# A change to a kernel

A Trainium2 kernel in raw Bass. Each change is traced through the code before it is run; then its result is given, and at the end why.

## The inputs

From the reference program:

~~~python
kernel_name = 'mk_gnn_preln_d2_gnn_r32_a3cde5'
~~~

The reference program's inputs, by name, type and shape:

~~~text
x: float32 [3125, 128]
src: int32 [100000]
dst: int32 [100000]
edge_weight: float32 [100000]
L0_gnn_ln1_g: float32 [128]
L0_gnn_ln1_b: float32 [128]
L0_gnn_W_head: float32 [128, 128]
L0_gnn_W_tail: float32 [128, 128]
L0_gnn_W_ent: float32 [128, 128]
L0_gnn_attn: float32 [1, 8, 16]
L0_gnn_ln2_g: float32 [128]
L0_gnn_ln2_b: float32 [128]
L0_gnn_W_ff1: float32 [512, 128]
L0_gnn_b_ff1: float32 [512]
L0_gnn_W_ff2: float32 [128, 512]
L0_gnn_b_ff2: float32 [128]
L1_gnn_W0: float32 [128, 128]
L1_gnn_b0: float32 [128]
L1_gnn_W1: float32 [128, 128]
L1_gnn_b1: float32 [128]
L1_gnn_W2: float32 [128, 128]
L1_gnn_b2: float32 [128]
~~~

## The kernel

This version passes the check below. Parts that the changes do not touch are left out, as marked.

~~~python
from contextlib import ExitStack
import concourse.bass as bass
from concourse import mybir
F32 = mybir.dt.float32
BF16 = mybir.dt.bfloat16
I32 = mybir.dt.int32
ALU = mybir.AluOpType
ACT = mybir.ActivationFunctionType
AX = mybir.AxisListType
P = 128
N_NODES = 3125
N_EDGES = 100000
F = 128
BN = 125
NB = N_NODES // BN
HEADS, HD = 8, 16
D_FF = 4 * F
FFC = D_FF // P
HOPS, ALPHA, SLOPE, EPS = 5, 0.15, 0.2, 1e-5
LAYERS = 3
TILES = -(-N_EDGES // P)
CHUNKS = 16
ITEM_COUNT = N_EDGES // P + NB
G = 4
SLOTS = 4
PER_ITER = G * SLOTS
ITEMS = -(-ITEM_COUNT // PER_ITER) * PER_ITER
ITERS = ITEMS // PER_ITER
GROUPS = ITERS * SLOTS
CI = ITEMS // CHUNKS
L = CI * P
GB = -(-GROUPS // P)
KB = -(-ITEMS // P)
BANK = 512
BPB = BANK // F
BANKS = -(-NB // BPB)
BIG = 1e30
PAD_ITEMS = ITEMS - ITEM_COUNT
FULL_ITERS = ITERS - PAD_ITEMS
assert PAD_ITEMS < CI and CI == ITERS
AHEAD = SLOTS - 1
TABLES = HOPS - 1
WN = 5
WINDOWS = N_NODES // WN
WPB = BN // WN
WIN_ITEM_COUNT = N_EDGES // P + WINDOWS
BG = 2
BUILD_HOPS = HOPS - 1
KW = -(-WIN_ITEM_COUNT // P)
WIN_ITEMS = KW * P
BUILD_ITERS = WIN_ITEMS // (BUILD_HOPS * SLOTS * BG)
CELL = NB * WN
ROW = P
WIN_SPARE = SLOTS * BG
RING = 5
assert FULL_ITERS < BUILD_ITERS < ITERS
assert WINDOWS * WN == N_NODES and WPB * WN == BN and BUILD_ITERS * BUILD_HOPS * SLOTS * BG == WIN_ITEMS
NEXT_BANK = (5, 6, 5, 6, 7)
assert NB % RING == 0 and len(NEXT_BANK) == RING
KEY = 32
assert KEY > NB
ROUND = 1.5 * 2.0 ** 23
PROJ = [(q // 2 * BANKS + q % 2 * BPB, min(NB, q // 2 * BANKS + (BPB if q % 2 == 0 else BANKS))) for q in range(7)]
assert PROJ[0][0] == 0 and PROJ[-1][1] == NB and all(p[1] == q[0] for p, q in zip(PROJ, PROJ[1:])) and 2 * BPB - 1 == BANKS
SCANS = 4
EXP_PARTS = 3
RADIX_BITS = 6
RADIX = 1 << RADIX_BITS
SORT_PASSES = 2
assert N_NODES + BN < RADIX ** SORT_PASSES
W_SUMS = (NB + 1) * F
MASKS = 9
assert PER_ITER == CHUNKS and ITEMS % CHUNKS == 0 and CHUNKS * HEADS == P and NB * BN == N_NODES
assert W_SUMS + NB + 1 <= BANKS * BANK and BANKS < 8
def bank_buckets(k):
    return k * BPB, min(NB, (k + 1) * BPB)
PARTS = ((0, (BANKS + 1) // 2), ((BANKS + 1) // 2, BANKS))
def part_buckets(part):
    return part[0] * BPB, min(NB, part[1] * BPB)
def gnn_stack(nc, a, out):
    ctx = ExitStack()
    with ctx:
        def sb(name, shape, dt=F32):
            return ctx.enter_context(nc.sbuf_tensor(name, shape, dt))
        def sem(name):
            return ctx.enter_context(nc.semaphore(name))
        def dram(name, shape, dt=F32):
            return nc.dram_tensor(name, shape, dt, kind="Internal").ap()
# ... lines 89 to 91 left out
        FIELDS = ("src", "dst", "edge_weight")
# ... lines 93 to 101 left out
        ps = ctx.enter_context(nc.psum_tensor("ps", [P, 8 * BANK], F32))
        def bank(k, n=BANK):
            return ps[:, k * BANK:k * BANK + n]
        small = bank(7)
# ... lines 106 to 116 left out
        iota_bn = iota_p[:, 0:BN]
# ... lines 118 to 155 left out
        U = sb("U", [P, 3 * L])
# ... lines 157 to 159 left out
        KEY_MAIN = L - P
# ... lines 161 to 163 left out
        def part(n):
            at[0] += n
            assert at[0] <= 3 * L
            return U[:, at[0] - n:at[0]]
# ... lines 168 to 190 left out
        row_f = [ga_flat[:, TILES + k * KB * P:TILES + (k + 1) * KB * P].rearrange("p (k e) -> p k e", e=P) for k in range(3)]
        assert 3 * KB * P <= NB * F and TILES + 3 * KB * P <= SLOTS * G * 2 * F
        sort_at = [0]
        def sort_part(*shape):
            n = shape[0] if len(shape) == 1 else shape[0] * shape[1]
            sort_at[0] += n
            assert sort_at[0] <= 2 * NB * F
            v = U[:, sort_at[0] - n:sort_at[0]]
            return v if len(shape) == 1 else v.rearrange("p (t c) -> p t c", c=shape[1])
        edges = sort_part(TILES, 4)
        s_raw = sort_part(TILES)
# ... lines 202 to 215 left out
        win_tmp = [U[:, 3 * WIN_ITEMS + k * WINDOWS:3 * WIN_ITEMS + (k + 1) * WINDOWS] for k in range(3)]
        assert 4 * WIN_ITEMS <= 2 * NB * F and 3 * WIN_ITEMS + 3 * WINDOWS <= 2 * NB * F and 3 * F + 2 * D_FF <= WIN_ITEMS
        cols_at = 2 * NB * F
        assert 4 * WIN_ITEMS <= (NB + 1) * F + NB * BN
        win_p, win_b, win_dd, win_same = (U[:, cols_at + k * WIN_ITEMS:cols_at + (k + 1) * WIN_ITEMS] for k in range(4))
        win_w = raw
        wrow = na.rearrange("p b f -> p (b f)")[:, 0:WIN_ITEMS]
        wtmp = na.rearrange("p b f -> p (b f)")[0:1, WIN_ITEMS:2 * WIN_ITEMS]
        gap_f = gap[:].bitcast(F32)
        gap_at = [0]
        def gap_part(s_, j, n):
            gap_at[0] += s_ * j * n
            return gap_f[:, gap_at[0] - s_ * j * n:gap_at[0]].rearrange("p (s j n) -> p s j n", s=s_, j=j)
        hot_p = gap_part(2, BG, P)
        prod = gap_part(2, BG, CELL)
        win_acc = gap_part(SLOTS, BG, ROW)
        hot_bk = gap_part(2, BG, NB)
        hot_d = gap_part(2, BG, WN)
        spare0 = gap_part(1, 1, WIN_SPARE)[0:1, 0, 0, :]
        dinv_row = gap_f[:, 0:N_NODES]
        wide = WPB * ROW
        ex_flat = ex_it[:].rearrange("p i h -> p (i h)")
        ring = [ex_flat[:, 0:wide], ex_flat[:, wide:2 * wide], fe_a[:].rearrange("p b f -> p (b f)")[:, 0:wide],
                x_sb.rearrange("p b f -> p (b f)")[:, 0:wide], ga_flat[:, 0:wide]]
        def cells_of(u):
            return ring[u][0:BN].rearrange("p (w n) -> p w n", n=ROW)[:, :, 0:CELL].rearrange(
                "p w (b d) -> p w b d", b=NB)
        turned_q = hot_flat[:, 0:RING * BN].rearrange("p (u n) -> p u n", n=BN)
        win_counted = sem("win_counted")
        win_summed = sem("win_summed")
        win_known = sem("win_known")
        win_rows_in = sem("win_rows_in")
        win_rows_ready = sem("win_rows_ready")
        win_turned = sem("win_turned")
        win_cols = sem("win_cols")
        win_out = sem("win_out")
        wrow_in = sem("wrow_in")
        cols_in = sem("cols_in")
        targets_ready = sem("targets_ready")
        pool_link = sem("pool_link")
        prod_ready = sem("prod_ready")
        cell_sums = sem("cell_sums")
        acc_ready = sem("acc_ready")
        acc_out = [sem(f"acc_out{k}") for k in range(SLOTS)]
        build_link = sem("build_link")
        hops_done = sem("hops_done")
        sum_link = sem("sum_link")
        dinv_ready = sem("dinv_ready")
        dinv_out = sem("dinv_out")
        dinv_in = sem("dinv_in")
        adj_in = [sem(f"adj_in{u}") for u in range(RING)]
        loops_in = sem("loops_in")
        conv_done = sem("conv_done")
        conv_scaled = sem("conv_scaled")
        conv_out = sem("conv_out")
        next_done = sem("next_done")
        next_out = sem("next_out")
        consts_in = sem("consts_in")
        dst_in = sem("dst_in")
        x_in = sem("x_in")
# ... lines 276 to 359 left out
        def staged_before(s):
            return GROUPS + AHEAD + (s - 1) * GROUPS
        def got_at(s, r, k, r0):
            if k < SLOTS - 1:
                return r * (16 * G) + 16 * G * (ITERS * s + 1)
            skipped = PAD_ITEMS * s
            if r0 < FULL_ITERS:
                return r * (16 * G) + 16 * (G * (ITERS * s + 1) - skipped)
            return r * (16 * (G - 1)) + 16 * (G * ITERS * s - skipped + FULL_ITERS + G - 1)
        def cut(*at):
            return list(zip(at[:-1], at[1:]))
        def msgs_before(s):
            return GROUPS + 1 + 2 * s * GROUPS
        def item_of(r, k, ahead=0):
            return r * PER_ITER + (k + ahead) * G
        def win_item(s, r, k, j=0):
            return r * (SLOTS * BG) + ((s - 1) * BUILD_ITERS * SLOTS * BG + k * BG + j)
        def steps_before(s):
            return (s - 1) * BUILD_ITERS * SLOTS
        WIN_COUNT_AT, WIN_GATHER_AT, WIN_ROWS_AT, WIN_TURN_AT, WIN_OUT_AT = 8, 14, 22, 26, 31
        KEY_LOAD_AT, KEY_AT, KEY_AT2 = 33, 36, 39
        WHY_BOUNDED = "a count of the NB bounds at or below the item"
        WHY_WINDOWS = "a window or a spare row after them"
        def buckets_of(pe, i):
            _, b = nc.values_load_multi_w_load_instructions(bucket_row[0:1, bass.ds(i, G)], engines=(pe.engine,),
                                                            min_val=0, max_val=NB,
                                                            skip_runtime_bounds_check_because=WHY_BOUNDED)
            return b
        def proj_view(q, col):
            k, n = q % 2 * BPB, PROJ[q][1] - PROJ[q][0]
            return ps[0:BN, k * BANK:(k + n) * BANK].rearrange("p (k n) -> p k n", n=BANK)[:, :, col * F:(col + 1) * F]
        def turned_rows(v):
            return ps[:, (4, 6, 0)[v] * BANK:(4, 6, 0)[v] * BANK + KB * P]
        def nodes_of(table):
            return table.rearrange("(b p) f -> p b f", p=BN)
        LOADS = 3 + 3 + LAYERS + 6 + LAYERS
        block = ctx.enter_context(nc.Block())
        @block.sync
        def _(sp):
            in_rows = {n: a[n][0:TILES * P].rearrange("(p t) -> p t", p=P) for n in FIELDS}
            sp.dma_start(dst_all, in_rows["dst"]).then_inc(dst_in, 16)
            sp.dma_start(dst_next, a["dst"][1:TILES * P + 1].rearrange("(p t) -> p t", p=P)).then_inc(dst_in, 16)
            for k, n in enumerate(FIELDS):
                of = a[n] if n != "edge_weight" else a[n].bitcast(I32)
                sp.dma_start(srt[:, k, :], of[0:TILES * P].rearrange("(t e) -> t e", e=P)).then_inc(edges_copied, 16)
            sp.dma_start(h0[0:BN], nodes_of(a["x"])).then_inc(x_in, 16)
# ... lines 406 to 414 left out
            loads += [(b_gcn[:, k:k + 1], a[f"L1_gnn_b{k}"].rearrange("(p o) -> p o", o=1)) for k in range(LAYERS)]
            assert len(loads) == LOADS
            for to, of in loads:
                sp.dma_start(to, of, allow_slow_non_contiguous=True).then_inc(consts_in, 16)
# ... lines 419 to 442 left out
            for n in range(steps):
                sp.dma_start(item_key_d.rearrange("c (k n) e -> n c k e", n=steps)[n],
                             row_f[1][n * CHUNKS:(n + 1) * CHUNKS]).then_inc(key_out, 16)
            sp.sem_inc(stored[SLOTS - 1], 16)
            sp.wait_ge(table_ready, 1)
            sp.dma_start(nodes_of(tab_he[:, 0:F]), na[0:BN]).then_inc(table_out, 16)
            sp.dma_start(nodes_of(tab_he[:, F:2 * F]), x_sb[0:BN]).then_inc(table_out, 16)
            for r0, r1 in cut(0, WIN_OUT_AT, KEY_LOAD_AT, FULL_ITERS, ITERS):
                if r0 == WIN_OUT_AT:
                    sp.wait_ge(win_known, 1)
# ... lines 453 to 458 left out
                if r0 == KEY_LOAD_AT:
                    sp.wait_ge(key_out, 16 * steps)
                    sp.wait_ge(win_out, 64)
                    for c in range(CHUNKS):
# ... lines 463 to 465 left out
                        sp.dma_start(key_last[c * HEADS:(c + 1) * HEADS, :],
                                     own[KEY_MAIN:L].partition_broadcast(HEADS)).then_inc(key_in, 16)
                with sp.Fori(r0, r1) as r:
                    for k in range(SLOTS):
                        sp.wait_ge(got[k], got_at(0, r, k, r0))
                        sp.dma_start(edge_fe[:, bass.ds(item_of(r, k), G), :],
                                     ga_wide[:, k, :, F:2 * F]).then_inc(stored[k], 16)
            sp.wait_ge(shares_ready, EXP_PARTS)
            for k in range(SLOTS):
                sp.wait_ge(stored[k], 16 * (ITERS + (k == SLOTS - 1)))
            with sp.Fori(0, ITERS) as r:
                for k in range(SLOTS):
                    sp.wait_ge(groups_done, r * SLOTS + (k + 1))
                    sp.dma_start(ga[:, k], edge_fe[:, bass.ds(item_of(r, k), G), :]).then_inc(loaded[k], 16)
            for k in range(SLOTS):
                sp.sem_inc(acc_out[k], 16 * BG)
            sp.wait_ge(targets_ready, 1)
            for n in range(HOPS):
                if n:
                    with sp.Fori(0, BUILD_ITERS) as r:
                        for k in range(SLOTS):
                            _, to = nc.values_load_multi_w_load_instructions(
                                target[0:1, bass.ds(win_item(n, r, k), BG)], engines=(sp.engine,), min_val=0,
                                max_val=WINDOWS + WIN_SPARE - 1, skip_runtime_bounds_check_because=WHY_WINDOWS)
                            sp.wait_ge(acc_ready, r * SLOTS + (steps_before(n) + k + 2))
                            for j in range(BG):
                                sp.dma_start(adj[:, bass.ds(to[j], 1), :].rearrange("p w c -> p (w c)"),
                                             win_acc[:, k, j, :]).then_inc(acc_out[k], 16)
                if n < HOPS - 1:
                    for k in range(BANKS):
                        b0, b1 = bank_buckets(k)
                        sp.wait_ge(sums_out, n * BANKS + k + 1)
                        sp.dma_start(nodes_of(tab_f)[:, b0:b1], na[0:BN, b0:b1]).then_inc(table_out, 16)
            for k in range(SLOTS):
                sp.wait_ge(acc_out[k], 16 * BG * (BUILD_HOPS * BUILD_ITERS + 1))
            sp.wait_ge(dinv_ready, 1)
            sp.dma_start(dinv_d.rearrange("(b p) -> p b", p=BN), dinv[0:BN],
                         allow_slow_non_contiguous=True).then_inc(dinv_out, 16)
            buckets_d = adj[:, 0:WINDOWS, :].rearrange("p (q w) c -> p q (w c)", q=NB)
            def load_bucket(u, q):
                sp.dma_start(ring[u], buckets_d[:, bass.ds(q, 1), :].rearrange("p q c -> p (q c)")
                             ).then_inc(adj_in[u], 16)
            sp.wait_ge(hops_done, 1)
# ... lines 509 to 516 left out
            for n in range(LAYERS):
                last = n == LAYERS - 1
                if not last:
                    passes = [(0, NB // RING - 1, RING), (NB // RING - 1, NB // RING, RING - NB)]
                else:
                    passes = [(0, NB // RING - 1, RING)]
                for r0, r1, ahead in passes:
                    with sp.Fori(r0, r1) as r:
                        for u in range(RING):
                            sp.wait_ge(conv_done, r * RING + (n * NB + u + 1))
# ... lines 527 to 534 left out
        def _(pool):
# ... lines 536 to 571 left out
            for k in range(KB):
                pool.indirect_dma_start(row_all[:, k, :], None, tiles,
                                        bass.IndirectOffsetOnAxis(ap=item_t[:, k:k + 1], axis=0)).then_inc(rows_in, 16)
            def gather_pass(before, table, to, r0=0, r1=ITERS):
                with pool.Fori(r0, r1) as r:
                    for k in range(SLOTS):
                        pool.wait_ge(staged, r * SLOTS + (before + k + 1))
                        pool.sem_inc(begun, 1)
                        for j in range(G - (k == SLOTS - 1 and r0 >= FULL_ITERS)):
                            pool.indirect_dma_start(
                                to[:, k, j, :], None, table,
                                bass.IndirectOffsetOnAxis(ap=stage[:, k, j:j + 1], axis=0)).then_inc(got[k], 16)
# ... lines 584 to 591 left out
            links = [0]
            def chain(ins):
                links[0] += 1
                ins.then_inc(pool_link, 1)
                pool.wait_ge(pool_link, links[0])
            g = nc.gpsimd
# ... lines 598 to 619 left out
        def _(act):
            def std(n, part=(0, BANKS)):
                c0, c1 = part_buckets(part)
                act.wait_ge(var_ready, n)
                nc.scalar.activation(stat[0:BN, 2, c0:c1], stat[0:BN, 1, c0:c1], ACT.Sqrt).then_inc(std_ready, 1)
            def turn_out(n, part):
                for k in range(*part):
                    b0, b1 = bank_buckets(k)
                    act.wait_ge(turned, n * BANKS + k + 1)
                    nc.scalar.copy(hT[:, b0 * BN:b1 * BN], bank(k, (b1 - b0) * BN)).then_inc(turned_out, 1)
            def stage_group(r, k, ahead=0):
                to = (k + ahead) % SLOTS
                nc.scalar.copy(stage[:, to, :], src_it[:, bass.ds(item_of(r, k, ahead), G)]).then_inc(staged, 1)
            def stage_pass(s):
                with act.Fori(0, ITERS) as r:
                    for k in range(SLOTS):
                        act.wait_ge(groups_done, r * SLOTS + (s * GROUPS + k + 1))
                        stage_group(r, k)
# ... lines 638 to 653 left out
            nc.scalar.copy(item_deg.rearrange("p k n g -> p k (n g)"), ps[:, 0:GB * BANK].rearrange(
                "p (k n) -> p k n", n=BANK)[:, :, 0:BN * G]).then_inc(item_degs_out, 1)
            act.wait_ge(logs_ready, 1)
            nc.scalar.activation(log_deg[0:BN], log_deg[0:BN], ACT.Ln).then_inc(logs_ready, 1)
            def score_groups(r0, r1):
                with act.Fori(r0, r1) as r:
                    for k in range(SLOTS):
                        act.wait_ge(hot_turned, r * SLOTS + (k + 1))
                        nc.scalar.copy(hot_t[:, k % 2], bank(k % 2)[0:BN].rearrange("p (g e) -> p g e", g=G)
                                       ).then_inc(hot_t_out, 1)
                        act.wait_ge(scores_done, r * SLOTS + (SLOTS + k))
                        act.wait_ge(stored[(k + AHEAD) % SLOTS], r * 16 + 16)
                        stage_group(r, k, AHEAD)
# ... lines 667 to 719 left out
            for n in range(LAYERS):
                with act.Fori(0, NB // RING) as r:
                    for u in range(RING):
                        act.wait_ge(conv_scaled, r * RING + (n * NB + u + 1))
                        nc.scalar.activation(turned_q[:, u, :], turned_q[:, u, :],
                                             ACT.Relu if n < LAYERS - 1 else ACT.Identity,
                                             bias=b_gcn[:, n:n + 1]).then_inc(conv_out, 1)
        @block.tensor
        def _(pe):
            def clear(banks):
                for k in banks:
                    nc.tensor.matmul(bank(k), zeros[:, 0:P], zeros[:], start=True, stop=False, skip_group_check=True)
            def sum_pass(s):
                for r0, r1 in ((0, BUILD_ITERS), (BUILD_ITERS, ITERS)) if s else ((0, ITERS),):
                    sum_groups(s, r0, r1, s > 0 and r0 == 0)
            def sum_groups(s, r0, r1, building):
                with pe.Fori(r0, r1) as r:
                    for k in range(SLOTS):
                        if building:
                            pe.wait_ge(prod_ready, r * SLOTS + (steps_before(s) + k + 1))
                            pe.wait_ge(acc_ready, r * SLOTS + (steps_before(s) + k + 1))
                            for j in range(BG):
                                mm = nc.tensor.matmul(ps[:, 7 * BANK + j * CELL:7 * BANK + (j + 1) * CELL],
                                                      hot_p[:, k % 2, j, :], prod[:, k % 2, j, :],
                                                      start=True, stop=True)
                            mm.then_inc(cell_sums, 1)
                        buckets = buckets_of(pe, item_of(r, k))
                        pe.wait_ge(msgs_ready, r * (2 * SLOTS) + (msgs_before(s) + 2 * (k + 1)))
                        for j, b in enumerate(buckets):
                            if s == 1:
                                nc.tensor.matmul(ps[0:BN, bass.ds(b + W_SUMS, 1)], hot[:, k, j, :],
                                                 w_it[:, bass.ds(r * PER_ITER + (k * G + j), 1)],
                                                 start=False, stop=False, skip_group_check=True)
                            mm = nc.tensor.matmul(ps[0:BN, bass.ds(b * F, F)], hot[:, k, j, :], ga[:, k, j, :],
                                                  start=False, stop=False, skip_group_check=True)
                        mm.then_inc(groups_done, 1)
            def turn(n, rows_, part):
                pe.wait_ge(h_ready, len(PARTS) * n + PARTS.index(part) + 1)
                for k in range(*part):
                    b0, b1 = bank_buckets(k)
                    for b in range(b0, b1):
                        t = nc.tensor.transpose(bank(k)[:, (b - b0) * BN:(b - b0 + 1) * BN], rows_[0:BN, b, :],
                                                ident[0:BN, 0:BN])
                    t.then_inc(turned, 1)
            pe.sem_inc(groups_done, SLOTS)
            pe.sem_inc(hots_used, SLOTS)
            pe.wait_ge(masks_set, MASKS)
            pe.wait_ge(zeros_set, 3)
# ... lines 768 to 801 left out
            for q, (b0, b1) in enumerate(PROJ):
# ... lines 803 to 805 left out
                for b in range(b0, b1):
                    mm = nc.tensor.matmul(bank(q % 2 * BPB + b - b0, 3 * F)[0:BN], hT[:, b * BN:(b + 1) * BN], w_qkv[:],
                                          start=True, stop=True)
                mm.then_inc(proj_done, 1)
            pe.wait_ge(proj_out, 2 * len(PROJ))
            pe.wait_ge(tails_out, 2 * len(PROJ))
# ... lines 812 to 823 left out
            for k in range(GB * G):
                mm = nc.tensor.matmul(small[0:BN, 0:NB], item_deg[:, k // G, :, k % G], grp_hot[:, k, :],
                                      start=(k == 0), stop=(k == GB * G - 1))
            mm.then_inc(degs_ready, 1)
            pe.wait_ge(scaled, 1)
            pe.wait_ge(bucket_in, 16)
            def score_groups(r0, r1):
                with pe.Fori(r0, r1) as r:
                    for k in range(SLOTS):
# ... lines 833 to 839 left out
                        for j, b in enumerate(buckets):
                            mm = nc.tensor.matmul(bank(2 + k % 2)[:, j * F:(j + 1) * F], hot_t[:, k % 2, j, :],
                                                  nb_pad[0:BN, bass.ds(b, 1), :].rearrange("p b f -> p (b f)"),
                                                  start=True, stop=True)
                        mm.then_inc(tails_ready, 1)
            score_groups(0, WIN_COUNT_AT)
            pe.wait_ge(win_counted, 1)
# ... lines 847 to 893 left out
            for part_ in PARTS:
# ... lines 895 to 898 left out
                for q in range(*part_):
# ... lines 900 to 909 left out
                    for b in range(b0, b1):
                        for c in range(FFC):
                            mm = nc.tensor.matmul(bank(4 + q % 2)[0:BN, (b - b0) * F:(b - b0 + 1) * F],
                                                  ffa[:, c, (b - b0) * BN:(b - b0 + 1) * BN], ff2_t[:, c, :],
                                                  start=(c == 0), stop=(c == FFC - 1))
                    mm.then_inc(ff2_done, 1)
            for part_ in PARTS:
                turn(2, na, part_)
            for k in range(BANKS):
                pe.wait_ge(turned_out, 2 * BANKS + k + 1)
                b0, b1 = bank_buckets(k)
                for b in range(b0, b1):
                    mm = nc.tensor.matmul(bank(k)[0:BN, (b - b0) * F:(b - b0 + 1) * F],
                                          hT[:, b * BN:(b + 1) * BN], w_gcn[:, 0, :], start=True, stop=True)
                mm.then_inc(gcn_done, 1)
            pe.wait_ge(table_ready, 1 + BANKS)
            def next_product(n, r, u):
                pe.wait_ge(conv_out, r * RING + (n * NB + u + 1))
                if n or u >= 2:
                    pe.wait_ge(next_out, r * RING + (n * NB + u - 1))
                nc.tensor.matmul(bank(NEXT_BANK[u], F)[0:BN], turned_q[:, u, :],
                                 w_gcn[:, n + 1, :] if n < LAYERS - 1 else ident[:],
                                 start=True, stop=True).then_inc(next_done, 1)
            for n in range(LAYERS):
# ... lines 934 to 936 left out
                with pe.Fori(0, NB // RING) as r:
                    for u in range(RING):
                        pe.wait_ge(loops_in, r * RING + (n * NB + u + 1))
                        cells = cells_of(u)
                        for b in range(NB):
                            mm = nc.tensor.matmul(bank(u, BN).rearrange("p (w d) -> p w d", d=WN), rows_[0:BN, b, :],
                                                  cells[:, :, b, :], start=(b == 0), stop=(b == NB - 1))
                        mm.then_inc(conv_done, 1)
                        if u:
                            next_product(n, r, u - 1)
                    next_product(n, r, RING - 1)
        @block.vector
        def _(dve):
            count = [0]
            def link(ins):
                count[0] += 1
                ins.then_inc(dve_link, 1)
                dve.wait_ge(dve_link, count[0])
            v = nc.vector
            def tt(to, x, y, op):
                link(v.tensor_tensor(to, x, y, op))
# ... lines 958 to 964 left out
                tt(scratch, to, to, ALU.mult)
                link(v.tensor_reduce(inv, scratch, AX.X, ALU.add))
                v.tensor_scalar(var, inv, 1.0 / F, EPS, ALU.mult, ALU.add).then_inc(var_ready, 1)
                dve.wait_ge(std_ready, n)
                link(v.reciprocal(inv, dev))
                tt(to, to, over_f(inv), ALU.mult)
            def over_f(x):
                return x.unsqueeze(2).to_broadcast([BN, x.shape[1], F])
            def over_nodes(k, n=NB):
                return rowvec[0:BN, k:k + 1, :].to_broadcast([BN, n, F])
            def onehots(to, r, k, ahead=0):
                return v.tensor_tensor(to[:, (k + ahead) % SLOTS],
                                       dloc[:, bass.ds(item_of(r, k, ahead), G)].unsqueeze(2).to_broadcast([P, G, BN]),
                                       iota_bn.unsqueeze(1).to_broadcast([P, G, BN]), ALU.is_equal)
            def message_pass(s):
                for r0, r1 in cut(0, FULL_ITERS, BUILD_ITERS, ITERS) if s else cut(0, ITERS):
                    message_groups(s, r0, r1, s > 0 and r0 < BUILD_ITERS)
                dve.wait_ge(groups_done, SLOTS + (s + 1) * GROUPS)
            def build_factors(s, r, k):
                i = win_item(s, r, k)
                v.tensor_tensor(hot_p[:, k % 2], win_p[:, bass.ds(i, BG)].unsqueeze(2).to_broadcast([P, BG, P]),
                                iota_p[:].unsqueeze(1).to_broadcast([P, BG, P]), ALU.is_equal)
                v.tensor_tensor(hot_bk[:, k % 2], win_b[:, bass.ds(i, BG)].unsqueeze(2).to_broadcast([P, BG, NB]),
                                iota_bn[:, 0:NB].unsqueeze(1).to_broadcast([P, BG, NB]),
                                ALU.is_equal).then_inc(build_link, 1)
                for j in range(BG):
                    v.tensor_scalar(hot_d[:, k % 2, j, :], iota_bn[:, 0:WN], win_dd[:, bass.ds(win_item(s, r, k, j), 1)],
                                    win_w[:, bass.ds(win_item(s, r, k, j), 1)], ALU.is_equal,
                                    ALU.mult).then_inc(build_link, 1)
                dve.wait_ge(build_link, r * (SLOTS * (BG + 1)) + (steps_before(s) + k + 1) * (BG + 1))
                v.tensor_tensor(prod[:, k % 2].rearrange("p j (b d) -> p j b d", d=WN),
                                hot_bk[:, k % 2].unsqueeze(3).to_broadcast([P, BG, NB, WN]),
                                hot_d[:, k % 2].unsqueeze(2).to_broadcast([P, BG, NB, WN]),
                                ALU.mult).then_inc(prod_ready, 1)
            def build_sums(s, r, k):
                dve.wait_ge(cell_sums, r * SLOTS + (steps_before(s) + k + 1))
                dve.wait_ge(acc_out[k], r * (16 * BG) + 16 * BG * ((s - 1) * BUILD_ITERS + 1))
                for j in range(BG):
                    before = win_acc[:, k, j - 1, 0:CELL] if j else win_acc[:, (k - 1) % SLOTS, BG - 1, 0:CELL]
                    ins = v.scalar_tensor_tensor(
                        out=win_acc[:, k, j, 0:CELL], in0=before,
                        scalar=win_same[:, bass.ds(win_item(s, r, k, j), 1)],
                        in1=ps[:, 7 * BANK + j * CELL:7 * BANK + (j + 1) * CELL], op0=ALU.mult, op1=ALU.add)
                    if j < BG - 1:
                        ins.then_inc(sum_link, 1)
                        dve.wait_ge(sum_link, r * (SLOTS * (BG - 1)) + ((steps_before(s) + k) * (BG - 1) + j + 1))
                ins.then_inc(acc_ready, 1)
                dve.wait_ge(acc_ready, r * SLOTS + (steps_before(s) + k + 2))
            def message_groups(s, r0, r1, building):
                with dve.Fori(r0, r1) as r:
                    for k in range(SLOTS):
                        if building:
                            build_factors(s, r, k)
                        if s == 0:
                            dve.wait_ge(loaded[k], r * 16 + 16)
                        else:
                            dve.wait_ge(got[k], got_at(s, r, k, r0))
                        onehots(hot, r, k).then_inc(msgs_ready, 1)
                        i = item_of(r, k)
                        rows_ = ga[:, k].rearrange("p g (h d) -> p (g h) d", h=HEADS)
                        by = ex_it[:, bass.ds(i, G), :].rearrange("p g h -> p (g h)").unsqueeze(2).to_broadcast(
                            [P, G * HEADS, HD])
                        v.tensor_tensor(rows_, rows_, by, ALU.mult).then_inc(msgs_ready, 1)
                        if building:
                            build_sums(s, r, k)
            def sort_edges():
                sort_count = [0]
                def chain(ins):
                    sort_count[0] += 1
                    ins.then_inc(sort_link, 1)
                    dve.wait_ge(sort_link, sort_count[0])
                dve.wait_ge(sort_in, 32)
                chain(v.memset(edges, 0.0))
                chain(v.tensor_copy(edges[:, :, 0], s_raw.bitcast(I32)))
                chain(v.tensor_copy(edges[:, :, 1], dst_allf))
                chain(v.tensor_copy(edges[:, :, 2], s_digit))
                dve.wait_ge(sort_masks, 3)
                for n in range(SORT_PASSES):
                    if n:
                        dve.wait_ge(sort_in, 32 + 16 * n)
                    chain(v.tensor_copy(s_raw.bitcast(I32), edges[:, :, 1]))
                    chain(v.tensor_scalar(s_raw.bitcast(I32), s_raw.bitcast(I32), *(
                        (RADIX - 1, None, ALU.bitwise_and) if n == 0 else (RADIX_BITS, None, ALU.arith_shift_right))))
                    chain(v.tensor_copy(s_digit, s_raw.bitcast(I32)))
                    for d in range(RADIX):
                        chain(v.tensor_scalar(s_raw, s_digit, float(d), 0.0, ALU.is_lt, ALU.add,
                                              accum_out=s_count[:, d:d + 1]))
                    dve.sem_inc(sort_counted, 1)
                    dve.wait_ge(sort_summed, n + 1)
                    chain(v.tensor_copy(s_base, bank(0, RADIX)))
                    steps, before = [0], sort_count[0]
                    STEPS = 8 + 4 * (n == 0)
                    with dve.Fori(0, TILES) as r:
                        def step(ins):
                            steps[0] += 1
                            ins.then_inc(sort_link, 1)
                            dve.wait_ge(sort_link, r * STEPS + (before + steps[0]))
                        v.tensor_tensor(s_hot, s_iota, s_digit[:, bass.ds(r, 1)].to_broadcast([P, RADIX]),
                                        ALU.is_equal).then_inc(sort_hot, 1)
                        step(v.tensor_copy(s_move, edges[:, bass.ds(r, 1), :].rearrange("p t c -> p (t c)")))
                        dve.wait_ge(sort_prefix, r + (n * TILES + 1))
                        step(v.tensor_tensor(s_tmp, s_base, bank(1, RADIX), ALU.add))
# ... lines 1067 to 1127 left out
            link(v.tensor_scalar(item_f[:, 3, :], item_f[:, 1, :], float(BN), None, ALU.mult))
            v.tensor_scalar(item_t[:], item_f[:, 2, :], float(TILES - 1), None, ALU.min).then_inc(tiles_known, 1)
            link(v.tensor_scalar(grp_i[:, 1, :], grp_i[:, 0, :], CHUNKS - 1, None, ALU.bitwise_and))
            link(v.tensor_scalar(grp_i[:, 0, :], grp_i[:, 0, :], CHUNKS.bit_length() - 1, None, ALU.arith_shift_right))
# ... lines 1132 to 1174 left out
            with dve.Fori(0, ITERS) as r:
                for k in range(SLOTS):
                    dve.wait_ge(hots_used, r * SLOTS + (k + 1))
                    v.tensor_tensor(hot_b[:, k], dloc_b[:, bass.ds(item_of(r, k), G)].unsqueeze(1).to_broadcast([P, BN, G]),
                                    iota_g, ALU.is_equal).then_inc(hots_ready, 1)
            dve.wait_ge(degs_ready, 1)
            v.tensor_scalar(log_deg[0:BN], small[0:BN, 0:NB], 1.0, None, ALU.max).then_inc(logs_ready, 1)
# ... lines 1182 to 1185 left out
            onehots(hot, 0, 0).then_inc(msgs_ready, 1)
            def score_groups(r0, r1):
                with dve.Fori(r0, r1) as r:
                    for k in range(SLOTS):
# ... lines 1190 to 1230 left out
            tt(win_it[:], win_it[:], win_f[:, 0, :], ALU.subtract)
            v.tensor_scalar(win_t[:], win_it[:], float(TILES - 1), None, ALU.min).then_inc(win_known, 1)
            score_groups(WIN_COUNT_AT, WIN_ROWS_AT)
            dve.wait_ge(win_rows_in, 16 * KW)
# ... lines 1235 to 1260 left out
            for k in range(SLOTS):
                dve.wait_ge(stored[k], 16 * (ITERS + (k == SLOTS - 1)))
            dve.sem_inc(key_free, 1)
            dve.wait_ge(score_out, -(-CI // BPB))
            def scan_carried(n, to, gaps, data, last, back, summing=False):
# ... lines 1266 to 1270 left out
                link(v.tensor_copy(rows[:], small[0:1, 0:4 * P].rearrange("o (k c h) -> o k h c", k=4, h=HEADS)))
                way = slice(None, None, -1) if back else slice(None)
                row = [rows[0:1, k, :, way] for k in range(4)]
                final, gate, first, last_ = (row[0], row[1], row[3], row[2]) if back else row
                gates, new, run, cut = (carry[0:1, k, :].rearrange("o (h c) -> o h c", h=HEADS) for k in range(4))
                link(v.memset(carry[0:1, 3, :], 1.0))
                link(v.memset(carry[0:1, 0:2, :], none))
                tt(cut[:, :, 1:], first[:, :, 1:], last_[:, :, :-1], ALU.not_equal)
                link(v.scalar_tensor_tensor(out=gates[:, :, 1:], in0=cut[:, :, :-1], scalar=-BIG,
                                            in1=gate[:, :, :-1], op0=ALU.mult, op1=ALU.add))
                if summing:
                    link(v.tensor_scalar(gates[:, :, 1:], gates[:, :, 1:], 0.0, None, ALU.is_equal))
                link(v.tensor_copy(new[:, :, 1:], final[:, :, :-1]))
                link(v.tensor_tensor_scan(carry[0:1, 2, :], carry[0:1, 0, :], carry[0:1, 1, :], none, *ops))
                to_col = carry[0:1, 4, :].rearrange("o (c h) -> o h c", h=HEADS)[:, :, way]
                if summing:
                    link(v.tensor_scalar(cut, cut, -1.0, 1.0, ALU.mult, ALU.add))
                    v.tensor_tensor(to_col, cut, run, ALU.mult).then_inc(carry_ready, 1)
                else:
                    v.scalar_tensor_tensor(out=to_col, in0=cut, scalar=-BIG, in1=run, op0=ALU.mult,
                                           op1=ALU.add).then_inc(carry_ready, 1)
                dve.wait_ge(carry_turned, n + 1)
# ... lines 1293 to 1300 left out
            dve.wait_ge(shifted, EXP_PARTS)
            link(v.tensor_scalar(bw, gap[:, 0:L], 0.0, None, ALU.is_equal))
            dve.wait_ge(exps_ready, EXP_PARTS)
            scan_carried(2, fw, bw, ex_flat, fw[:, L - 1:L], False, summing=True)
            scan_carried(3, bw[:, ::-1], gap[:, 1:L + 1][:, ::-1], fw[:, ::-1], bw[:, 0:1], True)
            dve.sem_inc(sums_known, 1)
            for n, part_ in enumerate(parts):
                dve.wait_ge(sum_logs_ready, n + 1)
                v.tensor_tensor(e_sc[:, part_], e_sc[:, part_], bw[:, part_], ALU.subtract).then_inc(shifted, 1)
            for n in range(-(-CI // BPB)):
                j0, j1 = n * BPB, min(CI, (n + 1) * BPB)
                dve.wait_ge(exp_turned, n + 1)
                v.tensor_copy(ex_it[:, j0 * CHUNKS:j1 * CHUNKS, :].rearrange("p i h -> p (i h)"),
                              bank(n % BANKS, (j1 - j0) * P)).then_inc(exp_out, 1)
            dve.wait_ge(exp_out, -(-CI // BPB))
            dve.sem_inc(acc_ready, 1)
            for n in range(HOPS):
                message_pass(n)
                if n == 0:
                    dve.wait_ge(targets_ready, 1)
                    dve.wait_ge(cols_in, 16)
                if n == 1:
                    link(v.tensor_scalar(stat[0:BN, 0, :], ps[0:BN, W_SUMS:W_SUMS + NB], 1.0, None, ALU.add))
                for k in range(BANKS):
                    b0, b1 = bank_buckets(k)
                    v.tensor_tensor(na[0:BN, b0:b1], bank(k, (b1 - b0) * F)[0:BN].rearrange("p (b f) -> p b f", f=F),
                                    fe_a[0:BN, b0:b1], ALU.add).then_inc(sums_out, 1)
                dve.wait_ge(sums_out, (n + 1) * BANKS)
                if n == 1:
                    link(v.tensor_scalar(w_deg[0:BN], stat[0:BN, 0, :], 0.0, None, ALU.is_gt))
                    v.tensor_scalar(dinv[0:BN], stat[0:BN, 0, :], 1e-30, None, ALU.max).then_inc(var_ready, 1)
                if n == HOPS - 2:
                    dve.wait_ge(std_ready, 4)
                    link(v.reciprocal(dinv[0:BN], dinv[0:BN]))
                    v.tensor_tensor(dinv[0:BN], dinv[0:BN], w_deg[0:BN], ALU.mult).then_inc(dinv_ready, 1)
            dve.sem_inc(hops_done, 1)
            tt(na[0:BN], na[0:BN], h0[0:BN], ALU.add)
            dve.wait_ge(x_again, 16)
# ... lines 1339 to 1344 left out
            tt(h0[0:BN], h0[0:BN], over_nodes(BFF2), ALU.add)
            dve.sem_inc(x_used, 1)
            for q in range(BANKS):
                b0, b1 = bank_buckets(q)
# ... lines 1349 to 1357 left out
            for k in range(BANKS):
                b0, b1 = bank_buckets(k)
                dve.wait_ge(gcn_done, k + 1)
                v.tensor_tensor(nb_[0:BN, b0:b1, :],
                                bank(k, (b1 - b0) * F)[0:BN].rearrange("p (b f) -> p b f", f=F),
                                dinv[0:BN, b0:b1].unsqueeze(2).to_broadcast([BN, b1 - b0, F]),
                                ALU.mult).then_inc(table_ready, 1)
            dve.wait_ge(dinv_in, 16)
            def add_loops(n, r, u):
                dve.wait_ge(adj_in[u % RING], r * 16 + 16 * (n * (NB // RING) + u // RING + 1))
                own = cells_of(u % RING)[:, :, bass.ds(r * RING + u, 1), :].rearrange("p w b d -> p w (b d)")
                v.tensor_tensor(own, own, ident[0:BN, 0:BN].rearrange("p (w d) -> p w d", d=WN),
                                ALU.add).then_inc(loops_in, 1)
            def scale_bucket(n, r, u):
                dve.wait_ge(conv_done, r * RING + (n * NB + u + 1))
                v.tensor_tensor(turned_q[:, u, :], bank(u, BN), dinv_row[:, bass.ds(r * (RING * BN) + u * BN, BN)],
                                ALU.mult).then_inc(conv_scaled, 1)
            def next_rows(n, r, u):
                dve.wait_ge(next_done, r * RING + (n * NB + u + 1))
                to = (na, nb_)[n % 2][0:BN, bass.ds(r * RING + u, 1), :].rearrange("p b f -> p (b f)")
                if n < LAYERS - 1:
                    ins = v.tensor_scalar(to, bank(NEXT_BANK[u], F)[0:BN], dinv[0:BN, bass.ds(r * RING + u, 1)], None,
                                          ALU.mult)
                else:
                    ins = v.tensor_tensor(to, bank(NEXT_BANK[u], F)[0:BN],
                                          h0[0:BN, bass.ds(r * RING + u, 1), :].rearrange("p b f -> p (b f)"), ALU.add)
                ins.then_inc(next_out, 1)
            for n in range(LAYERS):
                add_loops(n, 0, 0)
# ... lines 1387 to 1395 left out
_EDGE = {"src": 0, "dst": N_NODES + BN, "edge_weight": 0}
def kernel(**inputs):
# ... lines 1398 to 1402 left out
    for name, value in inputs.items():
# ... lines 1404 to 1407 left out
        args[name] = nc.dram_tensor("in_" + name, x.shape, mybir.dt.from_np(x.dtype), kind="ExternalInput").ap()
    out = nc.dram_tensor("out_0", (N_NODES, F), F32, kind="ExternalOutput").ap()
# ... lines 1410 to 1413 left out
~~~

## The check

Each version is built for the chip and then run in the instruction-level simulator with its race detector on. The run must end, and the outputs must be finite and agree with the reference within bounds. A version can fail by a data race, a semaphore race, a deadlock, NaN or inf, wrong values, a read of memory that it has not written, or a refusal by the build. The simulator fills memory that was never written with NaN and refuses most reads of bytes that still belong to an earlier tile.

## Change 1, to the kernel above

~~~diff
--- before.py
+++ after.py
@@ -53,7 +53,9 @@
 ROW = P
 WIN_SPARE = SLOTS * BG
 RING = 5
-assert FULL_ITERS < BUILD_ITERS < ITERS
+assert FULL_ITERS < BUILD_ITERS < ITERS and FULL_ITERS > 1
+assert SLOTS % 2 == 0 and 2 * BG * NB * WN <= BANK
+LAG = 2
 assert WINDOWS * WN == N_NODES and WPB * WN == BN and BUILD_ITERS * BUILD_HOPS * SLOTS * BG == WIN_ITEMS
 NEXT_BANK = (5, 6, 5, 6, 7)
 assert NB % RING == 0 and len(NEXT_BANK) == RING
@@ -385,6 +387,9 @@
                                                             min_val=0, max_val=NB,
                                                             skip_runtime_bounds_check_because=WHY_BOUNDED)
             return b
+        def cell_at(k, j):
+            at_ = 7 * BANK + (k % 2 * BG + j) * CELL
+            return ps[:, at_:at_ + CELL]
         def proj_view(q, col):
             k, n = q % 2 * BPB, PROJ[q][1] - PROJ[q][0]
             return ps[0:BN, k * BANK:(k + n) * BANK].rearrange("p (k n) -> p k n", n=BANK)[:, :, col * F:(col + 1) * F]
@@ -487,7 +492,7 @@
                             _, to = nc.values_load_multi_w_load_instructions(
                                 target[0:1, bass.ds(win_item(n, r, k), BG)], engines=(sp.engine,), min_val=0,
                                 max_val=WINDOWS + WIN_SPARE - 1, skip_runtime_bounds_check_because=WHY_WINDOWS)
-                            sp.wait_ge(acc_ready, r * SLOTS + (steps_before(n) + k + 2))
+                            sp.wait_ge(acc_ready, r * SLOTS + (steps_before(n) + k + 1 + LAG))
                             for j in range(BG):
                                 sp.dma_start(adj[:, bass.ds(to[j], 1), :].rearrange("p w c -> p (w c)"),
                                              win_acc[:, k, j, :]).then_inc(acc_out[k], 16)
@@ -739,7 +744,7 @@
                             pe.wait_ge(prod_ready, r * SLOTS + (steps_before(s) + k + 1))
                             pe.wait_ge(acc_ready, r * SLOTS + (steps_before(s) + k + 1))
                             for j in range(BG):
-                                mm = nc.tensor.matmul(ps[:, 7 * BANK + j * CELL:7 * BANK + (j + 1) * CELL],
+                                mm = nc.tensor.matmul(cell_at(k, j),
                                                       hot_p[:, k % 2, j, :], prod[:, k % 2, j, :],
                                                       start=True, stop=True)
                             mm.then_inc(cell_sums, 1)
@@ -977,7 +982,9 @@
                                        dloc[:, bass.ds(item_of(r, k, ahead), G)].unsqueeze(2).to_broadcast([P, G, BN]),
                                        iota_bn.unsqueeze(1).to_broadcast([P, G, BN]), ALU.is_equal)
             def message_pass(s):
-                for r0, r1 in cut(0, FULL_ITERS, BUILD_ITERS, ITERS) if s else cut(0, ITERS):
+                for r0, r1 in cut(0, 1, FULL_ITERS, BUILD_ITERS, ITERS) if s else cut(0, ITERS):
+                    if s and r0 == BUILD_ITERS:
+                        build_sums(s, BUILD_ITERS - 1, SLOTS - 1)
                     message_groups(s, r0, r1, s > 0 and r0 < BUILD_ITERS)
                 dve.wait_ge(groups_done, SLOTS + (s + 1) * GROUPS)
             def build_factors(s, r, k):
@@ -1004,12 +1011,12 @@
                     ins = v.scalar_tensor_tensor(
                         out=win_acc[:, k, j, 0:CELL], in0=before,
                         scalar=win_same[:, bass.ds(win_item(s, r, k, j), 1)],
-                        in1=ps[:, 7 * BANK + j * CELL:7 * BANK + (j + 1) * CELL], op0=ALU.mult, op1=ALU.add)
+                        in1=cell_at(k, j), op0=ALU.mult, op1=ALU.add)
                     if j < BG - 1:
                         ins.then_inc(sum_link, 1)
                         dve.wait_ge(sum_link, r * (SLOTS * (BG - 1)) + ((steps_before(s) + k) * (BG - 1) + j + 1))
                 ins.then_inc(acc_ready, 1)
-                dve.wait_ge(acc_ready, r * SLOTS + (steps_before(s) + k + 2))
+                dve.wait_ge(acc_ready, r * SLOTS + (steps_before(s) + k + 1 + LAG))
             def message_groups(s, r0, r1, building):
                 with dve.Fori(r0, r1) as r:
                     for k in range(SLOTS):
@@ -1025,8 +1032,8 @@
                         by = ex_it[:, bass.ds(i, G), :].rearrange("p g h -> p (g h)").unsqueeze(2).to_broadcast(
                             [P, G * HEADS, HD])
                         v.tensor_tensor(rows_, rows_, by, ALU.mult).then_inc(msgs_ready, 1)
-                        if building:
-                            build_sums(s, r, k)
+                        if building and (k or r0):
+                            build_sums(s, r if k else r - 1, (k - 1) % SLOTS)
             def sort_edges():
                 sort_count = [0]
                 def chain(ins):
@@ -1313,7 +1320,7 @@
                 v.tensor_copy(ex_it[:, j0 * CHUNKS:j1 * CHUNKS, :].rearrange("p i h -> p (i h)"),
                               bank(n % BANKS, (j1 - j0) * P)).then_inc(exp_out, 1)
             dve.wait_ge(exp_out, -(-CI // BPB))
-            dve.sem_inc(acc_ready, 1)
+            dve.sem_inc(acc_ready, LAG)
             for n in range(HOPS):
                 message_pass(n)
                 if n == 0:
~~~

### Trace

1. The hunks, in order.
 - Constants: a stronger assert, a new assert on `2 * BG * NB * WN <= BANK`, and `LAG = 2`.
 - `cell_at(k, j)`: a view in PSUM bank 7 at `(k % 2 * BG + j) * CELL`.
 - SP store: the `acc_ready` wait goes from `+ k + 2` to `+ k + 1 + LAG`.
 - TensorE: the cell product goes to `cell_at(k, j)`.
 - `message_pass`: an extra cut at 1, and a trailing `build_sums(s, BUILD_ITERS - 1, SLOTS - 1)`.
 - `build_sums`: `in1=cell_at(k, j)`, and its last wait rises by one.
 - `message_groups`: `build_sums` runs one group late.
 - `acc_ready` is seeded with 2 instead of 1.

2. Sizes. ITEM_COUNT = 781 + 25 = 806, ITEMS = 816, ITERS = 51, PAD_ITEMS = 10, FULL_ITERS = 41. WINDOWS = 625, WIN_ITEM_COUNT = 1406, WIN_ITEMS = 1408, BUILD_ITERS = 1408/32 = 44. The asserts read 41 < 44 < 51, 41 > 1, SLOTS even and 500 <= 512, all true. CELL = 125. Even slots take columns 0-249 of bank 7 and odd slots 250-499. Each matmul output stays in one bank, fp32 and 4-byte aligned. VectorE's `in1` is its only PSUM tensor, so the operand is legal.

3. Does the late schedule visit every group once? For s = 1, cut gives (0,1), (1,41), (41,44), (44,51). In (0,1), k=0 skips because `k or r0` is 0, and k=1,2,3 sum groups 0,1,2. In (1,41) at r=1, k=0 calls `build_sums(s, r - 1, 3)`, group 3, and k=1 sums group 4. A middle trip r=20, k=0 sums group 79. In (41,44) the first call at r=41 is group 163, and the last, at r=43, k=3, is group 174. Before (44,51) the added call sums group 175. That is 176 groups in order. `got_at` still sees r0 below 41 only for trips below 41.

4. Do the `acc_ready` values balance? With seed 2, group g (counted across hops) leaves the semaphore at g + 3. SP waits for `r*SLOTS + steps_before(n) + k + 1 + LAG` = g + 3, and so does VectorE after its sum. At g = 0 that is 3, at g = 175 it is 178, and at g = 176, the first group of hop 2, it is 179. These agree. `sum_link` is r*4 + steps + k + 1 = g + 1 for one link per group, also unchanged in order.

5. Could the later sum stall the machine? TensorE at group g waits `prod_ready >= g+1` and `acc_ready >= g+1`, the latter reached once sums 0..g-2 exist. VectorE at group g issues factors g, waits for `got`, forms messages g, then sums g-1 behind `cell_sums >= g`. For g = 1: sum 0 needs cells 0, which need prod 0 and `acc_ready >= 1`; both precede it. The final sum 175 needs cells 175, whose requirement is sum 174. A gather for g needs its `ga` slot free, hence the group four back, whose sum requirement lies further back still. No cycle appears.

6. Are `hot_p` and `prod` overwritten early? `build_factors` for g writes slot k % 2, last read by cells g-2. VectorE finished sum g-2 in the previous group, behind `dve.wait_ge(cell_sums, ...)` >= g-1. That wait covers matmul g-2, so the two-deep buffers hold. `hot_bk` and `hot_d` of g-2 were read by the product that those cells required.

7. `win_acc`: the sum for slot k waits `acc_out[k]` at 32 * (rounds + 1), covering the previous stores from that slot. For j = 0 the source `before` is the preceding group's last row, finished by the closing `acc_ready` wait. SP reading that row while VectorE reads it too is harmless. Bytes are safe.

8. Are the PSUM cells safe by byte? Cells g overwrite those of g-2. TensorE's `pe.wait_ge(acc_ready, ... + k + 1)` = g+1 against seed 2 means g-1 sums, that is 0..g-2. So the old half has been read. Byte overlap is ordered.

9. Are they safe by bank? Both halves sit in bank 7. Take g = 1. Its cell matmuls need `prod_ready >= 2` and `acc_ready >= 2`; the second holds from the seed alone. VectorE's sum of group 0 reads bank 7, columns 0-249, behind `cell_sums >= 1`, which matmul group 0 supplies. Matmul group 1 writes bank 7, columns 250-499, on all 128 partitions. Nothing makes it wait for sum 0, and sum 0 does not wait for `cell_sums >= 2`. The message matmuls of group 0 between them wait only on `msgs_ready`, raised before sum 0.

10. Could another wait order that pair? `build_factors(1)` and the messages of group 1 precede sum 0 on VectorE, so `prod_ready` = 2 releases TensorE without ordering it against the sum. The TensorE stream can be anywhere, delayed by `buckets_of` register loads or earlier message products, when the sum starts. At a middle group g = 80, `acc_ready >= 81` needs sums 0..78, while sum 79 is the one reading the bank. The same opening repeats for almost every building group. In the old version seed 1 demanded sums 0..g-1, closing it.

11. The Trainium skill's PSUM page says that TensorE writing and VectorE reading one bank and 32-partition quadrant at the same time collides even on disjoint columns, with no arbitration, and that waits must guard by bank and quadrant. All four quadrants are shared here. The printed conv code uses bank granularity too: `NEXT_BANK = (5, 6, 5, 6, 7)`.

12. Remaining places. `start=True` on cells g clears only the written bits of bank 7, and each cell is a single product, so values survive. The running sums use banks 0-6 (W_SUMS + 25 = 3353 < 3584). Seeding with `sem_inc(acc_ready, LAG)` comes from VectorE, whose later sums are the only other printed increments. The address `r - 1` starts at r = 1, so no negative item arises.

13. Weighing: counts, buffers and values hold, and no deadlock shows. One fault remains: from the second building group of hop 1, TensorE's write and VectorE's read in bank 7 have no order. The forecast is a PSUM bank conflict, reported as a data race. The doubt is whether the detector flags unordered bank sharing or only a real overlap in time, since the matmuls may often finish during VectorE's message multiply.

Verdict before the run: it fails with a data race (chance of passing: 35 in 100).

### Result

The version failed with a data race.

~~~text
PsumBankConflict: PSUM bank conflict (core 0): DVE READ(ps) and the earlier PE WRITE(ps) both use PSUM bank 7, partitions 0-31, and nothing orders them: the earlier instruction is PE instruction #2939 and engine DVE is only synchronized with PE instructions through #2929.
Prior Instruction I-4242 :  PE Matmult out=[dt.float32@ps_set+3959:[[4096, 128], [1, 125]]] in=[dt.float32@gap_set+887:[[3265, 128], [1, 125]], dt.float32@gap_set+384:[[3265, 128], [1, 128]]] start_tensor_calc=True stop_tensor_calc=True tile_size=(128, 128) tile_position=(0, 0)  update:S[cell_sums]++1
Current Instruction I-8818 : DVE TensorScalarPtr wait:S[acc_out0]>=32 out=[dt.float32@gap_set+1012:[[3265, 128], [1, 125]]] in=[dt.float32@gap_set+1908:[[3265, 128], [1, 125]], dt.float32@U_set+10624:[[19584, 128], [1, 1]], dt.float32@ps_set+3584:[[4096, 128], [1, 125]]] op0=AluOpType.mult reverse0=False op1=AluOpType.add reverse1=False apply_transpose=False is_tensor_scalar_addr=False is_scalar_tensor_tensor=True is_tensor_tensor_scan=False negate_second_output=False  update:S[sum_link]++1
~~~

## Trying a fix

Step 9 found it: PE #2939 writes column 3959, slot 1's second cell, while DVE, synchronized only through #2929, reads column 3584 for sum 0. TensorE's unchanged `acc_ready` threshold must rise by one with the seed; no spare bank exists beside the sums in banks 0-6.

~~~diff
--- before.py
+++ after.py
@@ -743,5 +743,5 @@
                         if building:
                             pe.wait_ge(prod_ready, r * SLOTS + (steps_before(s) + k + 1))
-                            pe.wait_ge(acc_ready, r * SLOTS + (steps_before(s) + k + 1))
+                            pe.wait_ge(acc_ready, r * SLOTS + (steps_before(s) + k + LAG))
                             for j in range(BG):
                                 mm = nc.tensor.matmul(cell_at(k, j),
~~~

Cells g now wait for g + 2, hence for sum g - 1, and sum g already waits for cells g, so bank 7 alternates in both directions. Sum g - 1 needs cells g - 1 and the stores of its `win_acc` slot from four groups back, and messages g precede it, so no cycle arises; group 0 passes on the seed and group 176 on sum 175. The late schedule stays. The remaining risk is a left-out wait or a second hidden fault, which weighs little. Chance of passing: 89 in 100.

The patched version passed the check.

The run confirms that one threshold closes the race; the patched version was not run on a chip. The patch cures the fault. It gives up cells g beside messages g, but keeps cells g beside factors and messages g + 1. With bank 7 alternating, the two halves of `cell_at` protect nothing more. "must rise" is too strong: sum g - 1 could instead wait for cells g, except for the sum of a hop's last building group, such as sum 175.

## Why change 1 failed

The deciding rule is in the message and in the Trainium skill's PSUM page: accesses by two engines to one bank and quadrant must be ordered, whatever the columns.

Before the change, the seed of 1 under TensorE's same threshold g + 1 made cells g wait for sums 0..g-1. That protected the bank as well as the bytes.

On a chip, the PSUM page says that an overlap in time raises PSUM_COLLISION, and colliding reads mostly return wrong data. Harm is therefore real when the two meet; how often they would is not run.

The trace in hindsight. The forecast of the trace was right, and steps 9 and 10 decided it with the exact pair, cells 1 against sum 0. Step 5 is false in "cells 175, whose requirement is sum 174": in the failing version they wait for `acc_ready` >= 176, which seed 2 plus 174 sums meets, so the requirement is sum 173. Its conclusion of no cycle stands. In the patched version the threshold is 177, and sum 174 is indeed required. The doubt in step 13, whether the checker flags missing order or only overlap in time, is settled: the message says "nothing orders them". The gather remark in step 5 leans on left-out lines, since the calls of `gather_pass` and `stage_pass` are not printed.

To carry over. When a PSUM result is double-buffered by splitting one bank into halves and a credit semaphore's seed is raised, check that the producer engine's next write to that bank is still ordered against the consumer's read of the other half. Disjoint columns in one bank and quadrant do not separate two engines.
